# A change to a kernel

A Trainium2 kernel in raw Bass. Each change is traced through the code before it is run; then its result is given, and at the end why.

## The inputs

From the reference program:

~~~python
kernel_name = 'mk_adj_ffn_d2_adj_r2_697c00'
~~~

The reference program's inputs, by name, type and shape:

~~~text
x: float32 [2048, 256]
adj: float32 [2048, 2048]
L0_ffn_gate_w: float32 [64, 256]
L0_ffn_w1: float32 [64, 256, 128]
L0_ffn_w3: float32 [64, 256, 128]
L0_ffn_w2: float32 [64, 128, 256]
L0_ffn_sw1: float32 [256, 256]
L0_ffn_sw3: float32 [256, 256]
L0_ffn_sw2: float32 [256, 256]
L1_gnn_W_sa: float32 [256, 256]
L1_gnn_a_sa: float32 [1, 512]
L1_gnn_W_gcnb: float32 [256, 256]
L1_gnn_b_gcnb: float32 [256]
L1_gnn_Wa: float32 [1, 512]
L1_gnn_ba: float32 [1]
L1_gnn_Wb: float32 [1, 512]
L1_gnn_bb: float32 [1]
L1_ffn_Wg: float32 [256, 8]
L1_ffn_W1: float32 [8, 256, 256]
L1_ffn_b1: float32 [8, 256]
L1_ffn_W2: float32 [8, 256, 256]
L1_ffn_b2: float32 [8, 256]
L1_ffn_gamma: float32 [8, 256]
L1_ffn_beta: float32 [8, 256]
~~~

## The kernel

This version passes the check below. Parts that the changes do not touch are left out, as marked.

~~~python
from contextlib import ExitStack
import concourse.bass as bass
from concourse import mybir
P = 128
N = 2048
D = 256
NT = N // P
DC = D // P
E0, H0, CAP = 64, 128, 512
E1, H1 = 8, 256
TOPK = 2
ROUTE_SCALE = 2.5
EPS = 1e-5
PAIRS = N * TOPK
U = 4
V = 8
T0 = -(-(PAIRS // P + E0 - 1) // U) * U
T1 = -(-(PAIRS // P + E1 - 1) // V) * V
NOWHERE = 2.0 ** 20
MAIN = E0
# ... lines 21 to 64 left out
def if_more(eng, tiles, rest, sems):
    n = eng.value_load(tiles, min_val=0, max_val=T0)
# ... lines 67 to 71 left out
def build(nc, x, adjb, gate, sw13, sw2, moe0, wgnn, wsaT, acol, wab, bab, bgcn, wg1, w1, w2, b1, b2, gamma, beta, out):
    ctx = ExitStack()
    with ctx:
        def sb(name, shape, dt=F32):
            return ctx.enter_context(nc.sbuf_tensor(name, shape, dt))
# ... lines 77 to 81 left out
        TT = [T0, T1]
        y_dram = [dram("y0_dram", (T0 * P, D)), dram("y1_dram", (PAIRS, D))]
# ... lines 84 to 92 left out
        w1_sb = sb("w1_sb", [P, E1, DC * H1])
        w2_sb = sb("w2_sb", [P, E1, DC * D])
# ... lines 95 to 105 left out
        gate_sb = sb("gate_sb", [P, DC, E0])
# ... lines 107 to 111 left out
        acol_sb = sb("acol_sb", [P, DC, 2])
        wab_sb = sb("wab_sb", [P, DC, 4])
        slw = sb("slw", [P, DC, P])
        bab_sb = sb("bab_sb", [P, 2])
        bgcn_sb = sb("bgcn_sb", [P, D])
        wg1_sb = sb("wg1_sb", [P, DC, E1])
        b1_sb = sb("b1_sb", [P, E1, DC])
        b2_sb = negs[0:1, :].rearrange("p (e d) -> p e d", e=E1)
        gam_bc = inc_buf[:, 0, :].rearrange("p (e d) -> p e d", e=E1)
        bet_bc = inc_buf[:, 1, :].rearrange("p (e d) -> p e d", e=E1)
        sg = mask[:, :, :].rearrange("p a n -> p (a n)").bitcast(F32).rearrange("p (h n) -> p h n", h=4)[:, 0:2, :]
        sth = negs[:, 0:1024].rearrange("p (h n) -> p h n", h=2)
        sav = negs[:, 1024:2048].rearrange("p (h n) -> p h n", h=2)
        ident = sb("ident", [P, P])
        ones_f = sb("ones_f", [1, P])
        ones_b = sb("ones_b", [P, P], BF16)
        tri_b = sb("tri_b", [P, P], BF16)
        iota_e = sb("iota_e", [P, P])
        iota_h = sb("iota_h", [P, P], F16)
        token_h = sb("token_h", [P, NT], F16)
        sp_h = sb("sp_h", [P, TOPK, NT], F16)
        sq_h = sb("sq_h", [P, TOPK, NT], F16)
        token_no = sb("token_no", [P, NT])
        ones_e = sb("ones_e", [P, E0])
        tile_no = sb("tile_no", [P, 1])
        eps_sb = sb("eps_sb", [P, 1])
        st6 = sb("st6", [P, NT, 6])
        st6l = sb("st6l", [P, 2, 6])
        mvl = sb("mvl", [P, U, 2])
        rsl = sb("rsl", [P, 2])
        mv = sb("mv", [P, NT, 2])
        rstd = sb("rstd", [P, NT])
        nrm = sb("nrm", [P, 2, P])
        rden = sb("rden", [P, 2])
        srn = sb("srn", [P, NT])
        vab = sb("vab", [P, NT, 2])
        att = sb("att", [P, U, 4])
        spare = rowsQ[:, :, :].rearrange("p t d -> p (t d)")
        lg, sel, rt1 = (spare[:, k * NT * E0:(k + 1) * NT * E0].rearrange("p (t e) -> p t e", e=E0) for k in range(3))
        mx8 = sb("mx8", [P, NT, 8])
        ix8 = sb("ix8", [P, NT, 8], U32)
        ixf = sb("ixf", [P, NT, TOPK])
        onehot = slbc[:, :].rearrange("p (k t e) -> p k t e", k=TOPK, e=E0)
        spare_b = spare[:, 3 * NT * E0:NT * DA].bitcast(BF16)
        cnt = spare_b[:, 0:NT * E0].rearrange("p (t e) -> p t e", e=E0)
        pre = spare_b[:, NT * E0:(2 * NT + 1) * E0].rearrange("p (t e) -> p t e", e=E0)
        tot = sb("tot", [P, 4, E0])
        toti = sb("toti", [P, E0], I32)
        slot = sb("slot", [P, TOPK, NT])
        slot_i = sb("slot_i", [P, TOPK, NT], I32)
        sp_i = sb("sp_i", [P, TOPK, NT], I32)
        sp_f = sb("sp_f", [P, TOPK, NT])
        sq_f = sb("sq_f", [P, TOPK, NT])
        back = sb("back", [P, TOPK, NT], I32)
        wts = sb("wts", [P, TOPK, NT])
        ws = sb("ws", [P, 4, NT])
        et_f = sb("et_f", [P, 1])
        et_i = sb("et_i", [P, 1], I32)
        et_junk = sb("et_junk", [P, E0])
        et_row = [sb("et_row0", [1, T0], I32), sb("et_row1", [1, T1], I32)]
        tiles_i = sb("tiles_i", [1, 1], I32)
        tab = [sb("tab0", [P, T0], I32), sb("tab1", [P, T1], I32)]
        idx_t = sb("idx_t", [P, V, 1], I32)
        tab_f = sb("tab_f", [P, T0])
        tab_n = sb("tab_n", [P, T1])
        pair_tab = sb("pair_tab", [P, T1], I32)
        pair_t = sb("pair_t", [P, V, 1], I32)
        onehot_p = [b[:, :, :].rearrange("p a n -> p (a n)").bitcast(F16)[:, 0:TOPK * N].rearrange("p (k t q) -> p k t q", k=TOPK, q=P)
                    for b in (inc_buf, adj_buf)]
        rows_flat = rowsP[:, :, :].rearrange("p t d -> p (t d)")
        onehot_q = [rows_flat.bitcast(F16)[:, 0:TOPK * NT * T].rearrange("p (k t q) -> p k t q", k=TOPK, q=T) for T in TT]
        xg1, y1_sb = (adj_buf[:, h, :].rearrange("p (v d) -> p v d", v=V) for h in range(2))
        back4 = [adj_buf[:, 0, :], adj_buf[:, 1, :], w1_rows[:, 0:N], w1_rows[:, N:2 * N]]
        bank = [ctx.enter_context(nc.psum_tensor(f"bank{i}", [P, 512], F32)) for i in range(6)]
        banks67 = ctx.enter_context(nc.psum_tensor("banks67", [P, 1024], F32))
        bank += [banks67[:, 0:512], banks67[:, 512:1024]]
        names = """halves ln0_done scaled st_y fill_ready filled const_in consts mask_ready count_done nrm_ready head_ready inc_ready adj_free prod_done x1_done
            dve pool_ch stats_ready rstd_ready ln_ready tr_done xts_ready xT_ready proj_done gnn_in
            lg_ready cnt_ready pos_done rt_ready  oh_ready table_done tab_ready et_in sh_h sh_t sh_g sh_y sh_x
            w0_ready slw_ready slbc_done slbc_ready e_neg e_exp e_ready pa_done pe_done at_z at_t o_ready o_t x3_done
            out_done gb_in w12_in pool_passed waits_passed wcol_ready sc_ready proj_used""".split()
        s = {n: sem(n) for n in names}
        x_in = [sem(f"x_in{i}") for i in range(4)]
        adj4_in = [sem(f"adj4_in{i}") for i in range(4)]
        adj_in = [sem(f"adj_in{i}") for i in range(2)]
        xn_out = [sem(f"xn_out{i}") for i in range(2)]
        m = [{n: sem(f"{n}_{l}") for n in "idx_ready tr_done x_ready h_done th_ready g_ready y_done y_ready wt_ready var_ready sd_ready pair_ready".split()}
             for l in range(2)]
        xg_in = [sem(f"xg_in{i}") for i in range(U)]
        xg_more = [sem(f"xg_more{i}") for i in range(U)]
        wm_in = [sem(f"wm_in{i}") for i in range(U)]
        wm_more = [sem(f"wm_more{i}") for i in range(U)]
        y_more = [sem(f"y_more{i}") for i in range(U)]
        y_out = [sem(f"y_out{i}") for i in range(U)]
        back_in = [sem(f"back_in{i}") for i in range(U)]
        back_used = sem("back_used")
        y1_out = [sem(f"y1_out{i}") for i in range(V)]
        xg1_in = [sem(f"xg1_in{i}") for i in range(V)]
        back4_in = [sem(f"back4_in{i}") for i in range(4)]
        block = ctx.enter_context(nc.Block())
        tiled = [a.rearrange("(t p) d -> t p d", p=P) for a in xn_dram]
        y_tiled = [a.rearrange("(t p) d -> t p d", p=P) for a in y_dram]
        CONSTS = 12
        @block.sync
        def _(sp):
            def load_adj(t, dst, signal):
                sp.dma_start(dst, adjb[bass.ds(t, 1), :, :].rearrange("a p n -> (a p) n")).then_inc(signal, 16)
            load_adj(0, adj4[0], adj4_in[0])
            for q in range(4):
                sp.dma_start(xs[:, 4 * q:4 * q + 4, :], x[4 * q * P:(4 * q + 4) * P, :].rearrange("(t p) d -> p t d", p=P)).then_inc(x_in[q], 16)
            for u in range(1, 4):
                load_adj(u, adj4[u], adj4_in[u])
            for dst, src in ((gate_sb[:, :, :], gate), (sw13_sb[:, :, :], sw13), (sw2_sb[:, :, :], sw2),
                             (wc_sb[:, :, 0:D], wgnn[:, :, 0:D]), (wc_sb[:, :, DA:DA + D], wgnn[:, :, D:2 * D]),
                             (wsaT_sb[:, :, :], wsaT), (acol_sb[:, :, :], acol), (wab_sb[:, :, :], wab),
                             (bab_sb[:, :], bab.partition_broadcast(P)), (bgcn_sb[:, :], bgcn.partition_broadcast(P)),
                             (wg1_sb[:, :, :], wg1), (b1_sb[:, :, :], b1),):
                sp.dma_start(dst, src).then_inc(s["const_in"], 16)
            sp.wait_ge(s["fill_ready"], 1)
            with sp.Fori(MAIN // U, T0 // U) as i:
                sp.dma_start(y_dram[0].rearrange("(i u p) d -> i p u d", u=U, p=P)[bass.ds(i, 1), :, :, :].rearrange("a p u d -> (a p) u d"),
                             xg[:, :, :]).then_inc(s["filled"], 16)
            def store_row(layer, t, c):
                half = c % 2
                sp.wait_ge(s["ln_ready"], 2 * NT * layer + t + 1)
                sp.dma_start(tiled[layer][bass.ds(t, 1), :, :].rearrange("a p n -> (a p) n"), xn_t[:, half, :]).then_inc(xn_out[half], 16)
            def loads_and_rows(t, c, i):
                if within(t + 4, NT):
                    sp.wait_ge(s["inc_ready"], t + 1)
# ... lines 241 to 249 left out
            def load_w(t, u, loads):
                e = sp.value_load(et_row[0][0:1, bass.ds(t, 1)], min_val=0, max_val=E0 - 1)
# ... lines 252 to 269 left out
            if_more(sp, tiles_i[0:1, 0:1], lambda: weights_and_results(MAIN, T0 - MAIN, wm_more, y_more),
                    [])
            sp.wait_ge(s["inc_ready"], NT)
# ... lines 273 to 283 left out
            sp.dma_start(gam_bc, gamma.rearrange("e d -> (e d)").partition_broadcast(P).rearrange("p (e d) -> p e d", e=E1)).then_inc(s["gb_in"], 16)
            sp.dma_start(bet_bc, beta.rearrange("e d -> (e d)").partition_broadcast(P).rearrange("p (e d) -> p e d", e=E1)).then_inc(s["gb_in"], 16)
# ... lines 286 to 289 left out
            for q in y1_out:
                sp.wait_ge(q, 16 * (T1 // V))
# ... lines 292 to 301 left out
        def _(pool):
# ... lines 303 to 316 left out
            pool.sem_inc(s["consts"], 1)
            own.link(pool.tensor_copy(iota_h[:, :], iota_e[:, :]))
            pool.tensor_copy(token_h[:, :], token_no[:, :]).then_inc(s["halves"], 1)
            pool.memset(xg[:, :, :], 0.0).then_inc(s["fill_ready"], 1)
            def add_adj(t, u):
                half = u % 2
                pool.wait_ge(s["head_ready"], t + 1)
                pool.tensor_tensor(inc_buf[:, half, :], inc_buf[:, half, :], adj4[u], ALU.add).then_inc(s["inc_ready"], 1)
# ... lines 325 to 364 left out
            pool.wait_ge(s["filled"], 16 * (T0 - MAIN) // U)
            gather_tiles(0)
            def gather_more():
                with pool.Fori(MAIN // U, T0 // U) as i:
                    for u in range(U):
                        gather_rows(0, U * i + u, u, True, xg_more)
                for q in y_more:
                    pool.wait_ge(q, 16 * (T0 - MAIN) // U)
            pool.wait_ge(s["rt_ready"], 1)
            pool.wait_ge(m[0]["tr_done"], MAIN)
            if_more(pool, tiles_i[0:1, 0:1], gather_more, [(m[0]["idx_ready"], T0 - MAIN), (s["pool_passed"], T0 - MAIN)])
# ... lines 376 to 378 left out
            def expert_step1(t, c, i):
                if within(t, T1):
                    gather_rows(1, t, c % V, True, xg1_in)
                if within(t - LAG, T1):
                    scatter_results(t - LAG, (c - LAG) % V)
            sweep(pool, expert_step1, V, 2 * V, T1, T1 + LAG, V)
        @block.scalar
        def _(act):
            act.wait_ge(s["consts"], 1)
# ... lines 388 to 390 left out
            def sqrt_count(t, half, reused):
                act.wait_ge(s["count_done"], t + 1)
                if reused:
                    wait(act, s["head_ready"], t - 1)
                act.activation(nrm[:, half, :], bank[half][:, 0:P], ACT.Sqrt).then_inc(s["nrm_ready"], 1)
# ... lines 396 to 419 left out
            act.activation(lg[:, 0:NT // 2, :], bank[6][:, :].rearrange("p (t e) -> p t e", e=E0), ACT.Copy).then_inc(s["lg_ready"], 1)
            act.activation(lg[:, NT // 2:NT, :], bank[7][:, :].rearrange("p (t e) -> p t e", e=E0), ACT.Copy).then_inc(s["lg_ready"], 1)
# ... lines 422 to 456 left out
            if_more(act, tiles_i[0:1, 0:1], lambda: functions(MAIN, T0 - MAIN),
                    [(m[0]["x_ready"], T0 - MAIN), (m[0]["th_ready"], T0 - MAIN)])
# ... lines 459 to 497 left out
            act.activation(lg[:, :, 0:E1], bank[6][:, 0:NT * E1].rearrange("p (t e) -> p t e", e=E1), ACT.Copy).then_inc(s["lg_ready"], 1)
            act.wait_ge(s["sc_ready"], 2)
            act.activation(ws[:, 1, :], ws[:, 0, :], ACT.Exp).then_inc(s["w0_ready"], 1)
            def copy_w1(t, half, reused):
                e = act.value_load(et_row[1][0:1, bass.ds(t, 1)], min_val=0, max_val=E1 - 1)
# ... lines 503 to 505 left out
            def relu_h(t, half, reused):
                e = act.value_load(et_row[1][0:1, bass.ds(t, 1)], min_val=0, max_val=E1 - 1)
# ... lines 508 to 517 left out
            act.wait_ge(s["const_in"], 16 * CONSTS)
# ... lines 519 to 521 left out
            def expert_step1(t, c, i):
                if within(t + 1, T1):
                    copy_w1(t + 1, (c + 1) % 2, c >= 1)
                    copy_x(1, t + 1, (c + 1) % 2, c >= 1)
                if within(t, T1):
                    relu_h(t, c % 2, True)
                if within(t - 3, T1):
                    sd_y(t - 3, (c - 3) % U)
            sweep(act, expert_step1, 0, 4, T1 - 4, T1 + 3, V)
        @block.vector
        def _(dve):
# ... lines 533 to 535 left out
            dve.wait_ge(s["consts"], 1)
            def normalise(dst, t):
                return dve.tensor_scalar(dst, xs[:, t, :], mv[:, t, 0:1], rstd[:, t:t + 1], ALU.subtract, ALU.mult)
            def mask_adj(t, turn, u):
                dve.wait_ge(adj4_in[u], 16 * turn + 16)
                wait(dve, s["count_done"], t - 1)
                dve.tensor_scalar(mask[:, u % 2, :], adj4[u], 0.0, None, ALU.is_gt).then_inc(s["mask_ready"], 1)
# ... lines 543 to 552 left out
            def heads(t, u, reused):
                half = u % 2
                dve.wait_ge(s["nrm_ready"], t + 1)
                if reused:
                    wait(dve, s["prod_done"], t - 1)
                link(dve.tensor_scalar(nrm[:, half, :], nrm[:, half, :], 1e-12, None, ALU.max))
                link(dve.reciprocal(nrm[:, half, :], nrm[:, half, :]))
                dve.scalar_tensor_tensor(out=inc_buf[:, half, :].rearrange("p (t i) -> p t i", i=P),
                                         in0=adj4[u].rearrange("p (t i) -> p t i", i=P), scalar=0.0,
                                         in1=nrm[:, half, :].unsqueeze(1).to_broadcast([P, NT, P]),
                                         op0=ALU.is_gt, op1=ALU.mult).then_inc(s["head_ready"], 1)
# ... lines 564 to 578 left out
            def finish_rows(t, half):
                dve.wait_ge(s["prod_done"], t + 1)
                link(dve.reciprocal(rden[:, half:half + 1], bank[2 + half][:, D:D + 1]))
                row = xs[:, bass.ds(t, 1), :].rearrange("p a d -> p (a d)")
                dve.scalar_tensor_tensor(out=row, in0=bank[2 + half][:, 0:D], scalar=rden[:, half:half + 1], in1=row,
                                         op0=ALU.mult, op1=ALU.add).then_inc(s["x1_done"], 1)
                dve.wait_ge(s["x1_done"], t + 1)
                statistics(t, half)
            heads(0, 0, False)
            mask_adj(1, 0, 1)
            dve.wait_ge(s["rstd_ready"], 1)
            link(dve.reciprocal(rstd[:, :], rstd[:, :]))
            for t in range(NT):
                last = normalise(rowsP[:, t, 0:D], t)
            last.then_inc(s["ln0_done"], 1)
            heads(1, 1, False)
            mask_adj(2, 0, 2)
            def aggregation_step(t, c, i):
                if within(t, NT):
                    heads(t, c % 4, True)
                if within(t + 1, NT):
                    mask_adj(t + 1, i + (c + 1) // 4, (c + 1) % 4)
                if within(t - 2, NT):
                    finish_rows(t - 2, c % 2)
                if within(t - 3, NT):
                    normalise_row(t - 3, 0, t - 3, c - 3)
            sweep(dve, aggregation_step, 2, 6, NT - 2, NT + 3, 4, own, 20)
            def choose(layer):
                E, T = (E0, T0) if layer == 0 else (E1, T1)
                logit = lg[:, :, 0:E]
                oh = onehot[:, :, :, 0:E]
                dve.wait_ge(s["lg_ready"], 3 if layer else 2)
                for t in range(NT):
                    last = dve.max(mx8[:, t, :], logit[:, t, :])
                link(last)
                if layer:
                    link(dve.tensor_tensor(ws[:, 0, :], mx8[:, :, 1], mx8[:, :, 0], ALU.subtract))
                dve.sem_inc(s["sc_ready"], 1)
                for t in range(NT):
                    last = dve.max_index(ix8[:, t, :], mx8[:, t, :], logit[:, t, :])
                link(last)
                link(dve.tensor_copy(ixf[:, :, :], ix8[:, :, 0:TOPK]))
                for k in range(TOPK):
                    last = dve.tensor_tensor(oh[:, k], iota_e[:, 0:E].unsqueeze(1).to_broadcast([P, NT, E]),
                                             ixf[:, :, k:k + 1].to_broadcast([P, NT, E]), ALU.is_equal)
                link(last)
                link(dve.memset(pre[:, 0, 0:E], 0.0))
                link(dve.tensor_tensor(cnt[:, :, 0:E], oh[:, 0], oh[:, 1], ALU.add))
# ... lines 627 to 635 stand in the diff
                    link(dve.reciprocal(ws[:, 0:2, :], ws[:, 0:2, :]))
                    link(dve.tensor_tensor(ws[:, 2, :], ws[:, 0, :], ws[:, 1, :], ALU.add))
                    link(dve.tensor_scalar(ws[:, 2, :], ws[:, 2, :], 1e-20, None, ALU.add))
                    link(dve.reciprocal(ws[:, 3, :], ws[:, 2, :]))
                    for k in range(TOPK):
                        last = dve.scalar_tensor_tensor(out=wts[:, k, :], in0=ws[:, k, :], scalar=ROUTE_SCALE, in1=ws[:, 3, :], op0=ALU.mult, op1=ALU.mult)
                    link(last)
                else:
# ... lines 644 to 649 stand in the diff
                    link(dve.tensor_scalar(tot[:, 0, 0:E], tt, float(CAP), float(P - 1), ALU.min, ALU.add))
                else:
                    link(dve.tensor_scalar(tot[:, 0, 0:E], tt, float(P - 1), None, ALU.add))
                link(dve.tensor_copy(toti[:, 0:E], tot[:, 0, 0:E]))
                link(dve.tensor_scalar(toti[:, 0:E], toti[:, 0:E], 7, None, ALU.arith_shift_right))
                link(dve.tensor_copy(tot[:, 1, 0:E], toti[:, 0:E]))
                link(dve.tensor_tensor_scan(tot[:, 2, 0:E], ones_e[:, 0:E], tot[:, 1, 0:E], 0.0, ALU.mult, ALU.add))
                link(dve.tensor_tensor(tot[:, 3, 0:E], tot[:, 2, 0:E], tot[:, 1, 0:E], ALU.subtract))
                link(dve.tensor_scalar(et_junk[:, 0:E], tot[:, 2, 0:E], tile_no[:, 0:1], None, ALU.is_le))
                link(dve.reduce_sum(et_f[:, :], et_junk[:, 0:E], X))
                link(dve.tensor_scalar(et_f[:, :], et_f[:, :], float(E - 1), None, ALU.min))
# ... lines 661 to 666 stand in the diff
                        h = slice(b * NT // 2, (b + 1) * NT // 2)
                        last = dve.tensor_scalar(rt1[:, h, :], pos, float(CAP), DROPPED, ALU.is_ge, ALU.mult)
                    link(last)
                    for b in range(2):
                        pos = bank[6 + b][:, :].rearrange("p (t e) -> p t e", e=E)
                        h = slice(b * NT // 2, (b + 1) * NT // 2)
                        last = dve.tensor_tensor(rt1[:, h, :], rt1[:, h, :], pos, ALU.add)
                    link(last)
                else:
                    link(dve.tensor_copy(rt1[:, :, 0:E], bank[7][:, 0:NT * E].rearrange("p (t e) -> p t e", e=E)))
                link(dve.scalar_tensor_tensor(out=rt1[:, :, 0:E], in0=tot[:, 3, 0:E].unsqueeze(1).to_broadcast([P, NT, E]), scalar=float(P),
                                              in1=rt1[:, :, 0:E], op0=ALU.mult, op1=ALU.add))
                for k in range(TOPK):
                    link(dve.tensor_tensor(sel[:, :, 0:E], oh[:, k], rt1[:, :, 0:E], ALU.mult))
                    link(dve.reduce_sum(slot[:, k, :], sel[:, :, 0:E], X))
                link(dve.tensor_copy(slot_i[:, :, :], slot[:, :, :]))
                link(dve.tensor_scalar(sp_i[:, :, :], slot_i[:, :, :], P - 1, None, ALU.bitwise_and))
                link(dve.tensor_copy(sp_h[:, :, :], sp_i[:, :, :]))
                link(dve.tensor_scalar(sp_i[:, :, :], slot_i[:, :, :], 7, None, ALU.arith_shift_right))
                link(dve.tensor_scalar(sp_i[:, :, :], sp_i[:, :, :], 2047, None, ALU.min))
                link(dve.tensor_copy(sq_h[:, :, :], sp_i[:, :, :]))
            def onehots(layer):
                T = TT[layer]
                dve.wait_ge(s["halves"], 1)
                for k in range(TOPK):
                    last = dve.tensor_tensor(onehot_q[layer][:, k], iota_h[:, 0:T].unsqueeze(1).to_broadcast([P, NT, T]),
                                             sq_h[:, k, :].unsqueeze(2).to_broadcast([P, NT, T]), ALU.is_equal)
                link(last)
                for k in range(TOPK):
                    dve.tensor_tensor(onehot_q[layer][:, k], onehot_q[layer][:, k], token_h[:, :].unsqueeze(2).to_broadcast([P, NT, T]), ALU.mult)
                    dve.tensor_tensor(onehot_p[layer][:, k], iota_h[:, :].unsqueeze(1).to_broadcast([P, NT, P]),
                                      sp_h[:, k, :].unsqueeze(2).to_broadcast([P, NT, P]), ALU.is_equal).then_inc(s["oh_ready"], 1)
                if layer == 0:
                    link(dve.tensor_scalar(sq_f[:, :, :], slot[:, :, :], DROPPED, None, ALU.is_lt))
                    link(dve.tensor_tensor(slot[:, :, :], slot[:, :, :], sq_f[:, :, :], ALU.mult))
                    link(dve.tensor_tensor(wts[:, :, :], wts[:, :, :], sq_f[:, :, :], ALU.mult))
                    link(dve.tensor_copy(back[:, :, :], slot[:, :, :]))
            def keep_table(layer):
                dve.wait_ge(s["table_done"], layer + 1)
                T = TT[layer]
                link(dve.tensor_copy(tab_f[:, 0:T], bank[6][:, 0:T]))
                link(dve.scalar_tensor_tensor(out=tab_f[:, 0:T], in0=tab_f[:, 0:T], scalar=-1.0, in1=bank[6][:, T0:T0 + T], op0=ALU.add, op1=ALU.add))
                link(dve.tensor_copy(tab[layer][:, :], tab_f[:, 0:T]))
                link(dve.tensor_scalar(tab[layer][:, :], tab[layer][:, :], N - 1, None, ALU.bitwise_and))
                if layer:
                    link(dve.tensor_scalar(tab_n[:, :], tab_f[:, 0:T], 0.0, NOWHERE, ALU.is_lt, ALU.mult))
                    link(dve.tensor_tensor(tab_n[:, :], tab_n[:, :], tab_f[:, 0:T], ALU.add))
                    link(dve.tensor_scalar(tab_f[:, 0:T], bank[6][:, T0:T0 + T], 0.0, float(N), ALU.is_gt, ALU.mult))
                    link(dve.tensor_tensor(tab_n[:, :], tab_n[:, :], tab_f[:, 0:T], ALU.add))
                    link(dve.tensor_copy(pair_tab[:, :], tab_n[:, :]))
                else:
                    link(dve.memset(rowsP[:, :, D:DA], 1.0))
                dve.sem_inc(s["tab_ready"], 1)
            choose(0)
            for c in range(4):
                for h in range(2):
                    dve.wait_ge(s["sh_t"], 2 * c + h + 1)
                    link(dve.scalar_tensor_tensor(out=sav[:, h, :], in0=sth[:, h, :], scalar=1.0, in1=bank[2 * h][:, :], op0=ALU.add, op1=ALU.mult))
                    if c:
# ... lines 726 to 739 stand in the diff
                dve.wait_ge(m[0]["th_ready"], t + 1)
                link(dve.scalar_tensor_tensor(out=av[:, half, 0:P], in0=th[:, half, 0:P], scalar=1.0, in1=bank[2 + half][:, 0:P], op0=ALU.add, op1=ALU.mult))
                if reused:
                    wait(dve, m[0]["y_done"], t - 1)
                dve.scalar_tensor_tensor(out=g_t[:, half, 0, :], in0=bank[2 + half][:, P:2 * P], scalar=0.5, in1=av[:, half, 0:P],
                                         op0=ALU.mult, op1=ALU.mult).then_inc(m[0]["g_ready"], 1)
            def copy_y(stores, t, u, turn):
                dve.wait_ge(m[0]["y_done"], t + 1)
                wait(dve, stores[u], 16 * turn)
                dve.tensor_copy(y_sb[:, u, :], bank[4 + u % 2][:, 0:D]).then_inc(m[0]["y_ready"], 1)
            def gated(first, n):
                stores = y_more if first else y_out
                gate_h(first, 0, first > 0)
                gate_h(first + 1, 1, first > 0)
                copy_y(stores, first, 0, 0)
                gate_h(first + 2, 0, True)
                copy_y(stores, first + 1, 1, 0)
                turns = (n - 4) // U
                def step(t, u, turn):
                    gate_h(t, u % 2, True)
                    copy_y(stores, t - 1, (u - 1) % U, turn)
                def some(i):
                    for j in range(U):
                        step(first + U * i + 3 + j, (3 + j) % U, i + (j >= 2))
                rolled(dve, turns, some, own, U)
                for t in range(first + U * turns + 3, first + n):
                    gate_h(t, t % 2, True)
                    copy_y(stores, t - 1, (t - 1) % U, (t - 1 - first) // U)
                copy_y(stores, first + n - 1, (n - 1) % U, (n - 1) // U)
            gated(0, MAIN)
            dve.wait_ge(s["rt_ready"], 1)
            for q in y_out:
                dve.wait_ge(q, 16 * MAIN // U)
            if_more(dve, tiles_i[0:1, 0:1], lambda: gated(MAIN, T0 - MAIN),
                    [(m[0]["g_ready"], T0 - MAIN), (m[0]["y_ready"], T0 - MAIN), (s["dve"], T0 - MAIN)])
            dve.wait_ge(s["const_in"], 16 * CONSTS)
            dve.wait_ge(s["wcol_ready"], DC)
            link(dve.tensor_copy(slw[:, :, :], wc_sb[:, :, D:D + 1].to_broadcast([P, DC, P])))
            link(dve.tensor_copy(wc_sb[:, :, DA + D:2 * DA], wab_sb[:, :, 0:2]))
            link(dve.tensor_copy(wv_sb[:, :, :], wab_sb[:, :, 2:4]))
            dve.sem_inc(s["gnn_in"], 1)
            def combine(t):
                for k in range(TOPK):
                    n = TOPK * t + k
# ... lines 784 to 817 left out
            def attention(t, turn, half, reused):
                dve.wait_ge(s["e_exp"], t + 1)
                dve.wait_ge(adj_in[half], 16 * turn + 16)
                if reused:
                    dve.wait_ge(s["pe_done"], t - 1)
                dve.scalar_tensor_tensor(out=inc_buf[:, half, :], in0=adj_buf[:, half, :], scalar=0.0, in1=negs[:, :],
                                         op0=ALU.not_equal, op1=ALU.mult).then_inc(s["e_ready"], 1)
                dve.wait_ge(s["e_ready"], t + 1)
            def finish_nodes(t, half):
                dve.wait_ge(s["pe_done"], t + 1)
                dve.wait_ge(s["at_t"], 2 * t + 2)
                link(dve.tensor_scalar(att[:, half, 0:2], att[:, half, 0:2], 0.5, 0.5, ALU.mult, ALU.add))
                link(dve.tensor_scalar(att[:, half, 2:3], bank[half][:, D:D + 1], 1e-5, None, ALU.add))
                link(dve.reciprocal(att[:, half, 3:4], att[:, half, 2:3]))
                link(dve.tensor_tensor(att[:, half, 2:3], att[:, half, 3:4], att[:, half, 0:1], ALU.mult))
                link(dve.tensor_tensor(av[:, half, :], bank[2 + half][:, 0:D], bgcn_sb[:, :], ALU.add))
                link(dve.tensor_scalar(av[:, half, :], av[:, half, :], att[:, half, 1:2], None, ALU.mult))
                dve.scalar_tensor_tensor(out=av[:, half, :], in0=bank[half][:, 0:D], scalar=att[:, half, 2:3], in1=av[:, half, :],
                                         op0=ALU.mult, op1=ALU.add).then_inc(s["o_ready"], 1)
            def add_nodes(t, half):
                dve.wait_ge(s["o_t"], t + 1)
                row = xs[:, bass.ds(t, 1), :].rearrange("p a d -> p (a d)")
                link(dve.scalar_tensor_tensor(out=row, in0=th[:, half, :], scalar=0.5, in1=row, op0=ALU.mult, op1=ALU.add))
                dve.tensor_scalar(row, row, 0.5, None, ALU.add).then_inc(s["x3_done"], 1)
                dve.wait_ge(s["x3_done"], t + 1)
                statistics(t, half)
            dve.wait_ge(s["slbc_ready"], 4)
            exponents(0)
            attention(0, 0, 0, False)
            exponents(1)
            attention(1, 0, 1, False)
            exponents(2)
            finish_nodes(0, 0)
            def attention_step(t, c, i):
                if within(t + 1, NT):
                    attention(t + 1, i + (c + 1) // 2, (c + 1) % 2, True)
                if within(t + 2, NT):
                    exponents(t + 2)
                if within(t - 1, NT):
                    add_nodes(t - 1, (c - 1) % 2)
                if within(t - 2, NT):
                    normalise_row(2 * NT + t - 2, 1, t - 2, c)
                if within(t, NT):
# ... lines 861 to 866 stand in the diff
            dve.wait_ge(s["et_in"], 32)
            dve.wait_ge(s["gb_in"], 48)
            def expert_step1(t, c, i):
                u, w, v = c % U, (c - 2) % U, (c - 2) % V
                if within(t - 2, T1):
                    e = dve.value_load(et_row[1][0:1, bass.ds(t - 2, 1)], min_val=0, max_val=E1 - 1)
                    dve.wait_ge(m[1]["sd_ready"], t - 1)
                    link(dve.reciprocal(att[:, w, 1:2], att[:, w, 0:1]))
                    wait(dve, y1_out[v], 16 * (i + (c - 2) // V))
                    normed = dve.tensor_scalar(y1_sb[:, v, :], bank[4 + w][:, 0:D], mvl[:, w, 0:1], att[:, w, 1:2], ALU.subtract, ALU.mult)
                    link(normed)
                    scaled = dve.tensor_tensor(y1_sb[:, v, :], y1_sb[:, v, :], gam_bc[:, bass.ds(e, 1), :].rearrange("p a d -> p (a d)"), ALU.mult)
                    scaled.then_inc(s["scaled"], 1)
                if within(t, T1):
                    dve.wait_ge(m[1]["y_done"], t + 1)
                    passed()
                    dve.bn_stats(st6l[:, c % 2, :], bank[4 + u][:, 0:D]).then_inc(s["st_y"], 1)
                if within(t - 2, T1):
                    dve.wait_ge(s["scaled"], t - 1)
                    dve.tensor_tensor(y1_sb[:, v, :], y1_sb[:, v, :], bet_bc[:, bass.ds(e, 1), :].rearrange("p a d -> p (a d)"), ALU.add).then_inc(m[1]["y_ready"], 1)
                if within(t, T1):
                    dve.wait_ge(s["st_y"], t + 1)
                    passed()
                    dve.bn_aggr(mvl[:, u, :], st6l[:, c % 2, :]).then_inc(m[1]["var_ready"], 1)
            sweep(dve, expert_step1, 0, V + 2, T1 - V + 2, T1 + 2, V, own, 2 * V)
            for q in range(4):
                dve.wait_ge(back4_in[q], 16 * TOPK)
                rows = back4[q].rearrange("p (k t d) -> p k t d", k=TOPK, d=D)
                for k in range(TOPK):
                    for j in range(4):
                        t = 4 * q + j
                        last = dve.scalar_tensor_tensor(out=xs[:, t, :], in0=rows[:, k, j, :], scalar=wts[:, k, t:t + 1], in1=xs[:, t, :],
                                                        op0=ALU.mult, op1=ALU.add)
                        if k:
                            last.then_inc(s["x3_done"], 1)
                    if k == 0:
                        link(last)
        @block.tensor
        def _(pe):
            pe.wait_ge(s["consts"], 1)
            def count(t, half, reused):
                pe.wait_ge(s["mask_ready"], t + 1)
                if reused:
                    pe.wait_ge(s["nrm_ready"], t - 1)
                for j in range(NT):
                    last = pe.matmul(bank[half][:, 0:P], ones_b[:, :], mask[:, half, j * P:(j + 1) * P], start=(j == 0), stop=(j == NT - 1))
                last.then_inc(s["count_done"], 1)
# ... lines 914 to 918 left out
            def aggregate(t, half, reused):
                if reused:
                    wait(pe, s["x1_done"], t - 1)
                product(s["inc_ready"], t, half, inc_buf, rowsP, D + 1, bank[2 + half], s["prod_done"])
            count(0, 0, False)
            count(1, 1, False)
            pe.wait_ge(s["const_in"], 16 * CONSTS)
            pe.wait_ge(s["ln0_done"], 1)
# ... lines 927 to 937 left out
                last.then_inc(s["proj_done"], 1)
            def aggregation_step(t, c, i):
                if within(t + 1, NT):
                    count(t + 1, (c + 1) % 2, c >= 1)
                if within(t, NT):
                    aggregate(t, c % 2, True)
                if within(t - 3, NT):
                    transposes(t - 3, (c - 3) % 2)
                if within(t - 4, NT):
                    logits(0, t - 4, c % 2, gate_sb, banks67[:, bass.ds((t - 4) * E0, E0)])
            sweep(pe, aggregation_step, 1, 5, NT - 1, NT + 4, 2)
            def positions(layer, E, banks, total):
                pe.wait_ge(s["cnt_ready"], layer + 1)
                per = NT // len(banks)
                for b, bk in enumerate(banks):
                    for j in range(per):
                        t = b * per + j
                        pe.matmul(bk[:, j * E:(j + 1) * E], tri_b[:, :], cnt[:, t, 0:E], start=True, stop=False)
                        pe.matmul(bk[:, j * E:(j + 1) * E], ones_b[:, :], pre[:, t, 0:E], start=False, stop=True)
                pe.matmul(total[:, 256:256 + E], ones_b[:, :], pre[:, NT, 0:E], start=True, stop=True).then_inc(s["pos_done"], 1)
            pe.wait_ge(s["lg_ready"], 2)
            def fill_table(layer):
                for n in range(TOPK * NT):
                    k, t = divmod(n, NT)
                    if t == 0:
                        pe.wait_ge(s["oh_ready"], TOPK * layer + k + 1)
                    last = pe.matmul(bank[6][:, k * T0:k * T0 + TT[layer]], onehot_p[layer][:, k, t, :], onehot_q[layer][:, k, t, :],
                                     start=(t == 0), stop=(t == NT - 1))
                last.then_inc(s["table_done"], 1)
            def shared_hidden(c, h):
                if c:
                    pe.wait_ge(s["sh_g"], 2 * (c - 1) + h + 1)
                for v in range(2):
                    for k in range(DC):
                        last = pe.matmul(bank[2 * h + v][:, :], sw13_sb[:, k, v * D + h * P:v * D + (h + 1) * P], xT[:, k, c * 512:(c + 1) * 512],
                                         start=(k == 0), stop=(k == DC - 1))
                last.then_inc(s["sh_h"], 1)
            for h in range(2):
                shared_hidden(0, h)
            positions(0, E0, [bank[6], bank[7]], bank[5])
            for c in range(4):
                for h in range(2):
                    if c:
                        shared_hidden(c, h)
                if c == 2:
                    fill_table(0)
                pe.wait_ge(s["sh_g"], 2 * c + 2)
                for j in range(4):
                    t = 4 * c + j
                    if t >= 2:
                        pe.wait_ge(s["sh_x"], t - 1)
                    for k in range(DC):
                        last = pe.matmul(bank[4 + j % 2][:, 0:D], sg[:, k, j * P:(j + 1) * P], sw2_sb[:, k, :], start=(k == 0), stop=(k == DC - 1))
                    last.then_inc(s["sh_y"], 1)
            pe.wait_ge(s["sh_x"], NT)
            def tr_x(layer, loads, rows, t, half, turn, reused):
                pe.wait_ge(loads, 16 * turn + 16)
                if reused:
                    wait(pe, m[layer]["x_ready"], t - 1)
                for c in range(DC):
                    last = pe.transpose(bank[half][:, c * P:(c + 1) * P], rows[:, c * P:(c + 1) * P], ident[:, :])
                last.then_inc(m[layer]["tr_done"], 1)
            def hidden0(loads, t, u, turn, reused):
                half = u % 2
                pe.wait_ge(m[0]["x_ready"], t + 1)
                pe.wait_ge(loads[u], 16 * turn + 16)
                if reused:
                    wait(pe, m[0]["g_ready"], t - 1)
                for v in range(2):
                    for k in range(DC):
                        last = pe.matmul(bank[2 + half][:, v * P:(v + 1) * P], wm[:, u, v * D + k * P:v * D + (k + 1) * P], xT_t[:, half, k, :],
                                         start=(k == 0), stop=(k == DC - 1))
                last.then_inc(m[0]["h_done"], 1)
            def down0(t, u):
                half = u % 2
                pe.wait_ge(m[0]["g_ready"], t + 1)
                if not isinstance(t, int) or t >= 2:
                    pe.wait_ge(m[0]["y_ready"], t - 1)
                pe.matmul(bank[4 + half][:, 0:D], g_t[:, half, 0, :], wm[:, u, 2 * D:3 * D], start=True, stop=True).then_inc(m[0]["y_done"], 1)
            def tr_x0(loads, t, u, turn, reused):
                tr_x(0, loads[u], xg[:, u, :], t, u % 2, turn, reused)
            def experts0(first, n):
                later, b = first > 0, first // U
                loads, weights = (xg_more, wm_more) if later else (xg_in, wm_in)
                tr_x0(loads, first, 0, 0, later)
                tr_x0(loads, first + 1, 1, 0, later)
                hidden0(weights, first, 0, 0, later)
                for j in (1, 2):
                    tr_x0(loads, first + j + 1, j + 1, 0, True)
                    hidden0(weights, first + j, j, 0, True)
                    down0(first + j - 1, j - 1)
                turns = (n - 4) // U
                with pe.Fori(0, turns) as i:
# ... lines 1031 to 1044 left out
            if_more(pe, tiles_i[0:1, 0:1], lambda: experts0(MAIN, T0 - MAIN),
                    [(m[0][q], T0 - MAIN) for q in ("tr_done", "h_done", "y_done")])
# ... lines 1047 to 1051 left out
            pe.wait_ge(m[0]["y_ready"], T0)
# ... lines 1053 to 1085 left out
            def attention_step(t, c, i):
# ... lines 1087 to 1090 left out
                if within(t - 3, NT):
                    logits(2, t - 3, (c - 3) % 2, wg1_sb, bank[6][:, bass.ds((t - 3) * E1, E1)])
            sweep(pe, attention_step, 0, 4, NT, NT + 3, 2)
            positions(1, E1, [bank[7]], bank[5])
# ... lines 1095 to 1106 left out
            def down1(t, u):
                half = u % 2
                e = pe.value_load(et_row[1][0:1, bass.ds(t, 1)], min_val=0, max_val=E1 - 1)
# ... lines 1110 to 1118 left out
            def expert_step1(t, c, i):
                if within(t + 1, T1):
                    tr_x(1, xg1_in[(c + 1) % V], xg1[:, (c + 1) % V, :], t + 1, (c + 1) % 2, i + (c + 1) // V, c >= 1)
                if within(t, T1):
                    hidden1(t, c % U, c >= 2)
                if within(t - 1, T1):
                    down1(t - 1, (c - 1) % U)
            sweep(pe, expert_step1, -1, V - 1, T1 - 1, T1 + 1, V)
def kernel(x, adj, L0_ffn_gate_w, L0_ffn_w1, L0_ffn_w3, L0_ffn_w2, L0_ffn_sw1, L0_ffn_sw3, L0_ffn_sw2, L1_gnn_W_sa, L1_gnn_a_sa,
# ... lines 1128 to 1140 left out
    columns = np.concatenate([wa[:, :D], wb[:, :D], wa[:, D:], wb[:, D:]], axis=0).T
    arrays = {
        "x": x,
        "adjb": np.asarray(adj).reshape(NT, P, NT, P).transpose(0, 3, 2, 1).reshape(NT, P, N),
        "gate": chunked(np.asarray(L0_ffn_gate_w).T),
# ... lines 1146 to 1149 left out
        "wsaT": chunked(np.asarray(L1_gnn_W_sa).T),
        "acol": chunked(np.asarray(L1_gnn_a_sa).reshape(2, D).T),
# ... lines 1152 to 1157 left out
        "b1": np.asarray(L1_ffn_b1).reshape(E1, DC, P).transpose(2, 0, 1),
# ... lines 1159 to 1169 left out
~~~

## The check

Each version is built for the chip and then run in the instruction-level simulator with its race detector on. The run must end, and the outputs must be finite and agree with the reference within bounds. A version can fail by a data race, a semaphore race, a deadlock, NaN or inf, wrong values, a read of memory that it has not written, or a refusal by the build. The simulator fills memory that was never written with NaN and refuses most reads of bytes that still belong to an earlier tile.

## Change 1, to the kernel above

~~~diff
--- before.py
+++ after.py
@@ -627,9 +627,7 @@
                 for t in range(NT):
                     link(dve.tensor_tensor(pre[:, t + 1, 0:E], pre[:, t, 0:E], cnt[:, t, 0:E], ALU.add))
                 dve.sem_inc(s["cnt_ready"], 1)
-            def place(layer):
-                E, T = (E0, T0) if layer == 0 else (E1, T1)
-                oh = onehot[:, :, :, 0:E]
+            def weigh(layer):
                 dve.wait_ge(s["w0_ready"], layer + 1)
                 if layer == 0:
                     link(dve.tensor_scalar(ws[:, 0:2, :], ws[:, 0:2, :], 1.0, None, ALU.add))
@@ -644,6 +642,8 @@
                     link(dve.tensor_scalar(ws[:, 2, :], ws[:, 1, :], 1.0, None, ALU.add))
                     link(dve.reciprocal(wts[:, 0, :], ws[:, 2, :]))
                     link(dve.tensor_tensor(wts[:, 1, :], wts[:, 0, :], ws[:, 1, :], ALU.mult))
+            def count_tiles(layer):
+                E = E1 if layer else E0
                 dve.wait_ge(s["pos_done"], layer + 1)
                 tt = bank[5][:, 256:256 + E]
                 if layer == 0:
@@ -661,6 +661,9 @@
                 if layer == 0:
                     link(dve.tensor_copy(tiles_i[0:1, :], tot[0:1, 2, E - 1:E]))
                 dve.tensor_copy(et_i[:, :], et_f[:, :]).then_inc(s["rt_ready"], 1)
+            def place(layer):
+                E = E1 if layer else E0
+                oh = onehot[:, :, :, 0:E]
                 if layer == 0:
                     for b in range(2):
                         pos = bank[6 + b][:, :].rearrange("p (t e) -> p t e", e=E)
@@ -726,14 +729,18 @@
                         dve.wait_ge(s["sh_y"], 4 * c)
                     dve.scalar_tensor_tensor(out=sg[:, h, :], in0=bank[2 * h + 1][:, :], scalar=0.5, in1=sav[:, h, :],
                                              op0=ALU.mult, op1=ALU.mult).then_inc(s["sh_g"], 1)
-                if c == 1:
-                    onehots(0)
+                if c == 0:
+                    weigh(0)
                 for j in range(4):
                     t = 4 * c + j
                     dve.wait_ge(s["sh_y"], t + 1)
                     dve.tensor_tensor(xs[:, t, :], bank[4 + j % 2][:, 0:D], xs[:, t, :], ALU.add).then_inc(s["sh_x"], 1)
+                    if t == 1:
+                        count_tiles(0)
                 if c == 0:
                     place(0)
+                if c == 1:
+                    onehots(0)
                 if c == 2:
                     keep_table(0)
             def gate_h(t, half, reused):
@@ -861,6 +868,8 @@
                     finish_nodes(t, c % 2)
             sweep(dve, attention_step, 1, 3, NT - 3, NT + 2, 2, own, 20)
             choose(1)
+            weigh(1)
+            count_tiles(1)
             place(1)
             onehots(1)
             keep_table(1)
~~~

### Trace

1. The hunks in order:
 - `place` is split: its first part becomes `weigh(layer)` (waits `w0_ready`; writes `ws`, `wts`).
 - The middle part becomes `count_tiles(layer)` (waits `pos_done`; reads `bank[5][:, 256:256+E]`; writes `tot`, `toti`, `et_*`, `tiles_i`; increments `rt_ready`).
 - The rest stays `place(layer)` (reads banks 6 and 7 and `tot`; writes `rt1`, `slot`, `sp_h`, `sq_h`).
 - In the shared loop, `weigh(0)` goes before the `c == 0` additions, `count_tiles(0)` after the addition for `t == 1`, and `onehots(0)` after the `c == 1` additions.
 - For layer 1 the three run in the old sequence.

2. Names. `weigh` uses no `E`, `T` or `oh` in its printed lines. `count_tiles` defines `E`, and `place` defines `E` and `oh`. In `place`, `tot[:, 3, 0:E]` comes from `count_tiles`, which ran earlier on the same engine through `link`. No operand changes its engine or memory.

3. `weigh(0)` now blocks vector at `dve.wait_ge(s["w0_ready"], 1)` before any `sh_x`. Could scalar need later tensor work first? Vector has already given `sh_g` 2 and `sc_ready` 1. The scalar lines that raise the first `w0_ready` are left out, so this cannot be decided and carries no verdict.

4. `count_tiles(0)` waits for `pos_done` 1. The tensor queue issues `positions(0, E0, [bank[6], bank[7]], bank[5])` before the `c == 0` output matmuls. `cnt_ready` was raised in `choose(0)`, so the wait can be met. No cycle here.

5. Who may write bank 5 while `count_tiles(0)` reads it? The tensor loop targets `bank[4 + j % 2][:, 0:D]`:
 - t=0: bank 4, no `sh_x` wait.
 - t=1: bank 5, no `sh_x` wait; vector waits `sh_y` 2 before its addition.
 - t=2: bank 4, waits `sh_x` 1.
 - t=3: bank 5, waits `sh_x` 2.
 On vector, the t=1 addition carries `.then_inc(s["sh_x"], 1)`, so `sh_x` reaches 2 when it completes. Only afterwards does `if t == 1: count_tiles(0)` run. Its first instruction is `dve.tensor_scalar(tot[:, 0, 0:E], tt, float(CAP), float(P - 1), ALU.min, ALU.add)`, with `tt` in bank 5, columns 256 to 319.

6. Does another wait hold t=3 back? Its remaining guard is `pe.wait_ge(s["sh_g"], 2 * c + 2)`, that is 2, already satisfied before `weigh(0)`. Neither `rt_ready` nor the `link` semaphore is waited on by tensor before t=3. So the t=3 write to bank 5 and vector's read of `tt` have no order between them. Vector's next `sh_x`, the third, comes after the read, but tensor asks for 3 only at t=4.

7. Do the disjoint columns save it? The writes cover columns 0 to 255, the read 256 to 319, and both span all four partition quadrants. The Trainium skill's PSUM page says a tensor write and a vector access in one bank and quadrant at once collide even at disjoint columns, that hardware does not arbitrate, and that PSUM must be guarded by bank and quadrant rather than address. The `start=True` of t=3 clears bits and not the data of columns 256 on, so stale values are not the fault; the unordered bank access is.

8. Was the old position ordered? There the read of `tt` followed the t=3 addition, when `sh_x` was 4. The next tensor write to bank 5, t=5, needed `sh_g` 4, which vector raises in `c == 1`, after `place(0)`. `shared_hidden(1, h)` writes only banks 0 to 3. So the old read was closed by `sh_g`, and the move to `t == 1` loses that protection.

9. `place(0)` still reads banks 6 and 7 after the `c == 0` additions. The next writer of bank 6 is `fill_table(0)`, which waits `oh_ready`, raised in `onehots(0)` after `place(0)`. That closes.

10. `onehots(0)` later: tensor reaches `fill_table(0)` in `c == 2`, after its `c == 1` outputs, which need `sh_x` only up to 6. Vector takes the remaining `c == 1` additions from `sh_y` values already due, then runs `onehots(0)`. `keep_table(0)` waits `table_done` at the end of `c == 2`; tensor issues the table before the `c == 2` outputs. No cycle in the printed lines.

11. Layer 1: `choose(1)`, `weigh(1)`, `count_tiles(1)`, `place(1)` repeat the former instruction sequence, so its bank 5 read has unchanged neighbours.

12. Weighing: the one fault the printed lines establish is the bank 5 conflict between vector's read of `tt` and tensor's t=3 matmul, released by `sh_x` 2. Its columns are disjoint and the read is short, so the actual overlap depends on timing; the missing order does not. The `w0_ready` wait stays undecided. The forecast is a data race reported on bank 5.

Verdict before the run: it fails with a data race (chance of passing: 23 in 100).

### Result

The version failed with a data race.

~~~text
PsumBankConflict: PSUM bank conflict (core 0): PE WRITE(bank5) and the earlier DVE READ(bank5) both use PSUM bank 5, partitions 0-31, and nothing orders them: the earlier instruction is DVE instruction #277 and engine PE is only synchronized with DVE instructions through #276.
Prior Instruction I-3494 : DVE TensorScalarPtr wait:S[pos_done]>=1 out=[dt.float32@tot_set:[[256, 128], [1, 64]]] in=[dt.float32@bank5_set+256:[[512, 128], [1, 64]], 512, 127] op0=AluOpType.min reverse0=False op1=AluOpType.add reverse1=False apply_transpose=False is_tensor_scalar_addr=False is_scalar_tensor_tensor=False is_tensor_tensor_scan=False negate_second_output=False  update:S[dve]++1
Current Instruction I-6289 :  PE Matmult wait:S[sh_x]>=2 out=[dt.float32@bank5_set:[[512, 128], [1, 256]]] in=[dt.float32@sw2_sb_set:[[512, 128], [1, 256]], dt.float32@mask_set+384:[[2048, 128], [1, 128]]] start_tensor_calc=True stop_tensor_calc=False tile_size=(128, 128) tile_position=(0, 0) 
~~~

## Trying a fix

Step 5 found this fault. I-6289, the t=3 matmul into bank 5, waits only for `sh_x` 2. The t=1 addition raises it as DVE #276; I-3494, the `tt` read, is #277. The read must follow `sh_y` 2 and precede that addition, so that `sh_x` 2 covers it.

~~~diff
--- before.py
+++ after.py
@@ -735,7 +735,7 @@
                     t = 4 * c + j
                     dve.wait_ge(s["sh_y"], t + 1)
-                    dve.tensor_tensor(xs[:, t, :], bank[4 + j % 2][:, 0:D], xs[:, t, :], ALU.add).then_inc(s["sh_x"], 1)
                     if t == 1:
                         count_tiles(0)
+                    dve.tensor_tensor(xs[:, t, :], bank[4 + j % 2][:, 0:D], xs[:, t, :], ALU.add).then_inc(s["sh_x"], 1)
                 if c == 0:
                     place(0)
~~~

The read now lies between the t=1 write, through `sh_y` 2, and the t=3 write, through `sh_x` 2. Columns 256 to 319 keep their data. No cycle appears: `pos_done` precedes `sh_y` in the tensor queue, and t=2 writes bank 4. The failing run got past the `w0_ready` wait. What remains is a hidden fault in left-out users of `rt_ready` or in the later `onehots(0)`; printed waits close those seen. Chance of passing: 88 in 100.

The patched version passed the check.

The run confirms that the read of `tt` between `sh_y` 2 and the t=1 addition closes the conflict in the simulator; the patched version was not run on a chip. The patch cures the fault. It orders more than needed: only the first instruction of `count_tiles(0)` reads bank 5, yet the t=1 addition, and with it tensor's t=3 matmul, now follows all of it. Reading `tt` alone before that addition would order less.

## Why change 1 failed

The rule is that TensorE and VectorE must be kept apart per PSUM bank and quadrant, even at disjoint columns; it comes from the Trainium skill's PSUM page. Before the change the read came after all four additions, and the next bank 5 write, t=5, waited for `sh_g` 4, raised only after `place(0)`.

A chip would be harmed too whenever the accesses overlap: that page gives `PSUM_COLLISION` and mostly wrong data for colliding readers. Whether the two accesses overlap in this kernel on a chip was not tested.

The trace in hindsight. Step 6 decided it, with the bank from step 5, the disjoint columns from step 7 and the lost protection from step 8; these steps hold. Step 3 left the `w0_ready` wait open because the scalar lines are left out; the failing run had already reached the read in `count_tiles(0)`, so `weigh(0)` had been passed, and the patched version keeps that position. Step 9 names a next writer only for bank 6, so its close does not cover bank 7; the patched version keeps that order and passed the simulator.

To carry over. When a PSUM read is moved earlier among additions that release another engine's matmuls, find which semaphore value the next write to that bank waits for, and check that it is raised after the read, counting the whole bank and quadrant even at disjoint columns.
